# A change to a kernel

A Trainium2 kernel in Tile for eight cores. Each change is traced through the code before it is run; then its result is given, and at the end why.

## The reference

~~~python
import numpy as np
import jax
import jax.numpy as jnp
def _softmax(x, axis=-1):
    return jax.nn.softmax(x, axis=axis)
def _gelu(x):
    return jax.nn.gelu(x, approximate=True)
def _silu(x):
    return jax.nn.silu(x)
def _sigmoid(x):
    return jax.nn.sigmoid(x)
def _layernorm(x, axis=-1, eps=1e-5):
    m = jnp.mean(x, axis=axis, keepdims=True)
    v = jnp.var(x, axis=axis, keepdims=True)
    return (x - m) / jnp.sqrt(v + eps)
def _scatter_add(tgt, idx, src, axis=0):
    return tgt.at[idx].add(src)
def _segment_sum(src, seg, n):
    return jax.ops.segment_sum(src, seg, n)
kernel_name = 'mk_adj_resnorm_d2_adj_128_ea44a4'
def setup_float32(seed: int = 0):
    np.random.seed(seed)
    _w = jnp.asarray
    def _rec_inputs():
        import jax
        import jax.numpy as jnp
        _gk = jax.random.key(0)
        x = -0.000929 + 1 * jax.random.normal(jax.random.fold_in(_gk, 1), (8192, 128), jnp.float32)
        _w = (1.0 + jnp.arange(8192, dtype=jnp.float32)) ** -0.5
        _w = _w / _w.mean()
        _pij = jnp.clip(0.000976562 * _w[:, None] * _w[None, :], 0.0, 1.0)
        _a = jax.random.uniform(jax.random.fold_in(_gk, 2), (8192, 8192)) < _pij
        _a = jnp.logical_or(_a, jnp.swapaxes(_a, -1, -2))
        _a = jnp.logical_or(_a, jnp.eye(8192, dtype=bool))
        _af = _a.astype(jnp.float32)
        _af = _af * jax.random.uniform(jax.random.fold_in(_gk, 3), (8192, 8192), jnp.float32, 0.05, 5.41998)
        adj = _af
        return x, adj
    x, adj = _rec_inputs()
    def _L0_gnn_setup():
        import jax, jax.numpy as jnp
        import numpy as np
        IN_F, OUT_F = (128, 128)
        R, LEV, N = (2, 2, 8192)
        JD = (R - 1) * LEV + 1
        key = jax.random.key(0)
        ks = jax.random.split(key, 7)
        x = jax.random.normal(ks[0], (N, IN_F), dtype=jnp.float32)
        d_list = jax.random.uniform(ks[1], (JD, N), dtype=jnp.float32)
        U = jax.random.normal(ks[2], (N, N), dtype=jnp.float32)
        Vt = jax.random.normal(ks[3], (N, N), dtype=jnp.float32)
        bound = float(np.sqrt(6.0 / (IN_F + OUT_F)))
        weight = jax.random.uniform(ks[4], (IN_F, OUT_F), dtype=jnp.float32, minval=-bound, maxval=bound)
        filt = jax.random.uniform(ks[5], (JD, N), dtype=jnp.float32, minval=0.9, maxval=1.1)
        bias = jnp.zeros((OUT_F,), dtype=jnp.float32)
        return {'x': x, 'd_list': d_list, 'U': U, 'Vt': Vt, 'weight': weight, 'filt': filt, 'bias': bias}
    _L0_gnn_all = _L0_gnn_setup()
    _L0_gnn_in = {k: v for k, v in _L0_gnn_all.items() if k in ('d_list', 'weight', 'filt', 'bias', )}
    del _L0_gnn_all
    def _L1_gnn_setup():
        import jax, jax.numpy as jnp
        import numpy as np
        N, E, D = (8192, 8192, 128)
        key = jax.random.key(0)
        k1, k2 = jax.random.split(key)
        X = jax.random.normal(k1, (N, D), dtype=jnp.float32)
        H = jax.random.uniform(k2, (N, E), dtype=jnp.float32)
        return {'X': X, 'H': H}
    _L1_gnn_all = _L1_gnn_setup()
    _L1_gnn_in = {k: v for k, v in _L1_gnn_all.items() if k in ()}
    del _L1_gnn_all
    return {
        "x": x,
        "adj": adj,
        "L0_gnn_d_list": _L0_gnn_in["d_list"],
        "L0_gnn_weight": _L0_gnn_in["weight"],
        "L0_gnn_filt": _L0_gnn_in["filt"],
        "L0_gnn_bias": _L0_gnn_in["bias"],
    }
def reference_float32(x, adj, L0_gnn_d_list, L0_gnn_weight, L0_gnn_filt, L0_gnn_bias):
    import jax
    import jax.numpy as jnp
    def _L0_gnn_ref(x, d_list, U, Vt, weight, filt, bias):
        import jax, jax.numpy as jnp
        import numpy as np
        IN_F, OUT_F = (128, 128)
        R, LEV, N = (2, 2, 8192)
        JD = (R - 1) * LEV + 1
        xw = x @ weight
        Vxw = Vt @ xw
        scale = jnp.sum(d_list * filt * d_list, axis=0)
        out = U @ (scale[:, None] * Vxw)
        return out + bias
    def _L1_gnn_ref(X, H):
        import jax, jax.numpy as jnp
        import numpy as np
        N, E, D = (8192, 8192, 128)
        msg = jnp.matmul(H.T, X)
        inv_deg = 1.0 / H.sum(axis=0)
        inv_deg = jnp.where(jnp.isinf(inv_deg), 0.0, inv_deg)
        return msg * inv_deg[:, None]
    x = _layernorm(x + _L0_gnn_ref(x, L0_gnn_d_list, adj, adj, L0_gnn_weight, L0_gnn_filt, L0_gnn_bias), axis=-1)
    x = _layernorm(x + _L1_gnn_ref(x, adj), axis=-1)
    return x
_drawn_inputs = setup_float32
def setup_float32(seed=0):
    import zlib
    import numpy as np
    out = dict(_drawn_inputs(seed))
    spreads = {'L0_gnn_bias': (0.0, 0.1)}
    factors = {}
    for name, (base, spread) in spreads.items():
        noise = np.random.default_rng([zlib.crc32(name.encode()), seed]).standard_normal(out[name].shape)
        drawn = base * np.exp(spread * noise) if base else spread * noise
        out[name] = jnp.asarray(drawn.astype(out[name].dtype))
    for name, factor in factors.items():
        out[name] = (out[name] * factor).astype(out[name].dtype)
    return out
def setup_inputs():
    return {k: jnp.asarray(v).astype(jnp.bfloat16) for k, v in setup_float32(0).items()}
def reference(**inputs):
    out = reference_float32(**{k: v.astype(jnp.float32) for k, v in inputs.items()})
    return jax.tree.map(lambda v: v.astype(jnp.bfloat16), out)
~~~

## The kernel

This version passes the check below.

~~~python
import contextlib
import concourse.bass as bass
import concourse.tile as tile
from concourse import mybir
from concourse.replica_groups import get_cc_xor_peer_info
BF = mybir.dt.bfloat16
F32 = mybir.dt.float32
ALU = mybir.AluOpType
ACTF = mybir.ActivationFunctionType
GROUPS = [list(range(8))]
P = 128
KB = 1024
EPS = 1e-5
PEO = {mybir.EngineType.PE}
def input_shard_spec():
    ax = ("core_a", "core_b", "hbm")
    return {
        "x": (ax, None),
        "L0_gnn_d_list": (None, ax),
        "L0_gnn_filt": (None, ax),
    }
def kernel(tc, ins, outs):
    nc = tc.nc
    x, adj = ins["x"], ins["adj"]
    dl, fl = ins["L0_gnn_d_list"], ins["L0_gnn_filt"]
    w, bias = ins["L0_gnn_weight"], ins["L0_gnn_bias"]
    out = outs[0]
    sync_dep = mybir.DependencyInfo(mybir.DependencyClass.Sync, mybir.DependencyReason.DATA)
    with (
        tc.sbuf_pool(name="big", bufs=1) as big,
        tc.sbuf_pool(name="small", bufs=1) as sm,
        tc.psum_pool(name="ps", bufs=1) as pp,
    ):
        at = [big.tile([P, 32, P, 2], BF, name=f"at{k}", offset=16 * KB * k) for k in range(8)]
        xt = [big.tile([P, 8, 256], BF, name=f"xt{c}", offset=128 * KB + 4 * KB * c) for c in range(4)]
        NST = 5
        STG = 144 * KB
        z = [big.tile([P, 8, P], BF, name=f"z{k}", offset=164 * KB + 2 * KB * k) for k in range(8)]
        h = [big.tile([P, 8, 4, 130], BF, name=f"h{g}", offset=180 * KB + g * 8320) for g in range(2)]
        zl = [sm.tile([P, P], BF, name=f"zl{k}", tag="zl", bufs=2) for k in range(8)]
        hl = [sm.tile([P, 4, 130], BF, name=f"hl{g}") for g in range(2)]
        yt = [sm.tile([P, P], BF, name=f"yt{k}") for k in range(2)]
        wt = sm.tile([P, P], BF, name="wt")
        ones = sm.tile([1, P], BF, name="ones")
        zeros = sm.tile([1, P], BF, name="zeros")
        sT = sm.tile([P, 8], F32, name="sT")
        one3 = sm.tile([3, 1], F32, name="one3")
        xb = sm.tile([P, 8, P], F32, name="xb")
        epst = sm.tile([P, 1], F32, name="epst")
        warm = sm.tile([P, 1], F32, name="warm")
        LATE = 112 * KB
        dd = big.tile([3, 1024], BF, name="dd", offset=LATE)
        ff = big.tile([3, 1024], BF, name="ff", offset=LATE + 2 * KB)
        s3 = big.tile([3, 1024], F32, name="s3", offset=LATE + 3 * KB + 1024)
        bt = big.tile([1, P], BF, name="bt", offset=LATE + 8 * KB)
        bsb = big.tile([P, P], F32, name="bsb", offset=LATE + 8 * KB + 512)
        xo = big.tile([P, 4, 256], BF, name="xo", offset=LATE + 9 * KB)
        nc.scalar.dma_start(out=xo[:], in_=x[:, :].rearrange("(c p e) f -> p c (e f)", c=4, e=2))
        st0 = big.tile([P, 2048], BF, name="st0", offset=STG)
        for arm in tc.SwitchCoreId([mybir.EngineType.SP], n=128):
            r0 = 1024 * (arm.logical % 8)
            for d in (0, 2):
                nc.sync.dma_start(out=st0[32 * d : 32 * d + 64], in_=adj[r0 : r0 + 64, 2048 * d : 2048 * d + 4096].rearrange("(q e) (d j) -> e d q j", e=2, d=2)[0])
        nc.scalar.dma_start(out=dd[:], in_=dl[:, :])
        nc.scalar.dma_start(out=ff[:], in_=fl[:, :])
        nc.scalar.dma_start(out=wt[:], in_=w[:, :])
        nc.scalar.dma_start(out=bt[:], in_=bias[:].unsqueeze(0))
        pid = nc.sync.partition_id()
        apid = nc.scalar.partition_id()
        arow = adj[bass.ds(pid * 1024, 1024), :].rearrange("(c s q e) (d j) -> c e s d q j", c=4, s=4, q=32, e=2, d=4)
        acol = adj[:, bass.ds(pid * 1024, 1024)].rearrange("(r c p e) j -> c e p r j", r=8, c=4, p=P, e=2)
        ov = out[:, :].rearrange("(r c p e) f -> c p r (e f)", r=8, c=4, p=P, e=2)
        rows = []
        def throttle(d, q, n):
            if len(q) >= n:
                tc.add_manual_dep(d.ins, q[-n].ins.name, sync_dep, reason="throttle")
            q.append(d)
        def load_chunk(k):
            for c in range(4):
                if (k, c) == (0, 0):
                    nc.vector.tensor_tensor(s3[:], dd[:], ff[:], ALU.mult)
                    nc.vector.tensor_tensor(s3[:], s3[:], dd[:], ALU.mult)
                n = 4 * k + c
                st = big.tile([P, 2048], BF, name=f"st{n}", offset=STG + 4 * KB * (n % NST)) if n else st0
                for d in (0, 2) if n else ():
                    throttle(nc.sync.dma_start(out=st[32 * d : 32 * d + 64], in_=arow[k // 2, k % 2, c, d : d + 2]), rows, 4)
                nc.vector.transpose(
                    at[k][:].rearrange("p m i e -> p m (i e)").bitcast(F32)[:, :, 32 * c : 32 * c + 32],
                    st[:].bitcast(F32).rearrange("p (a m q) -> p m a q", a=2, q=16),
                )
        first = contextlib.ExitStack()
        cc = first.enter_context(tc.collective(replica_groups=GROUPS, shared_outs=[t[:] for t in xt + z], sems=12))
        with tc.manual_schedule(engines={mybir.EngineType.Pool}):
            nc.gpsimd.memset(epst[:], EPS)
            nc.gpsimd.memset(one3[:], 1.0)
            nc.gpsimd.memset(ones[:], 1.0)
            nc.gpsimd.memset(zeros[:], 0.0)
            for g in range(2):
                nc.gpsimd.memset(hl[g][:, :, 128:130], 1.0)
        wsb = big.tile([P, P], BF, name="wsb", offset=LATE + 14 * KB)
        nc.vector.memset(wsb[:], 0.0)
        order = contextlib.ExitStack()
        order.enter_context(tc.manual_schedule(engines=PEO | {mybir.EngineType.DVE}))
        load_chunk(0)
        def to_all(cc, pieces, sem, acquire):
            for arm in tc.SwitchCoreId([mybir.EngineType.Pool]):
                near, far = [], []
                for d in range(8):
                    to = get_cc_xor_peer_info(arm.logical, d, node_id_4=arm.node_id_4)
                    if to.peer_dma_mask == 0xFFFF:
                        near.append(to)
                    else:
                        far.append(to)
                        mask = to.peer_dma_mask
                def send(peers, engines):
                    moves = []
                    for src, dst in pieces:
                        ends = [bass.Dst(dst(arm.logical % 8), rid=to.peer_routing_id, pnc=to.peer_pid, write_sem=sem.sem) for to in peers]
                        moves.append(([src], ends))
                    return bass.RemoteDMATransfer(pieces=moves, dma_engine_mask=engines)
                cc.remote_dma_fused([send(far, mask), send(near, 0xFFFF ^ mask)])
                cc.wait_inc(sem, 64, acquire=[acquire])
        def spread(dst, src):
            return [(src[16 * a : 16 * a + 16], lambda r, a=a: dst[16 * r : 16 * r + 16, a]) for a in range(8)]
        for c in range(3):
            cc.remote_dma_broadcast_einops(xt[c][:], xo[:, c], remote_sem=cc.sems[8 + c], repeat="R (a q) f -> S (R q) a f", sizes={"q": 16})
            cc.wait_inc(cc.sems[8 + c], 16, acquire=[xt[c][:]])
        to_all(cc, spread(xt[3], xo[:, 3]), cc.sems[11], xt[3][:])
        ps2 = [pp.tile([P, 4, P], F32, name=f"ps2_{g}") for g in range(2)]
        py2 = pp.tile([P, 2, 512], F32, name="py2", tag="py", bufs=1)
        invs = [sm.tile([P, 2], F32, name=f"inv{g}") for g in range(4)]
        for t in invs:
            nc.gpsimd.memset(t[:], 0.0)
        ps3 = []
        def new_ps3(g):
            t = pp.tile([P, 2, 129], F32, name=f"ps3_{g}", tag=("py" if g == 3 else f"ps3_{g}"), bufs=1)
            nc.tensor.matmul(t[:].rearrange("p a b -> p (a b)"), zeros[:], zeros[:, 0:1].to_broadcast([1, 258]), start=True, stop=False, skip_group_check=True)
            ps3.append(t)
        def stage1(k, i, w=64):
            py = py2[:, k % 2, 0:P]
            for n in range(64):
                nc.tensor.matmul(
                    py[:, i : i + w],
                    xt[n // 16][:, n % 16 // 2, 128 * (n % 2) : 128 * (n % 2) + 128],
                    at[k][:, n // 2, i : i + w, n % 2],
                    start=(n == 0),
                    stop=(n == 63),
                )
            if i + w == P:
                nc.scalar.copy(yt[k % 2][:], py)
        last_zl = [None]
        def zmat(k, cc):
            pz = pp.tile([P, P], F32, name=f"pz{k}", tag="pz", bufs=1)
            nc.tensor.matmul(pz[:], yt[k % 2][:], wt[:], start=True, stop=True)
            last_zl[0] = nc.scalar.activation(zl[k][:], pz[:], ACTF.Copy, scale=sT[:, k : k + 1])
            to_all(cc, spread(z[k], zl[k]), cc.sems[k], z[k][:])
        def unit2(i, kz):
            for a in range(8):
                nc.tensor.matmul(
                    ps2[i // 4][:, i % 4, :],
                    at[i][:, 8 * (kz // 2) + a, :, kz % 2],
                    z[kz][:, a, :],
                    start=False,
                    stop=(kz == 7 and a == 7),
                    skip_group_check=True,
                )
        nc.scalar.activation(warm[:], epst[:], ACTF.Abs_reciprocal_sqrt)
        for k in range(1, 7):
            load_chunk(k)
        def warm_up(n):
            for i in range(n):
                nc.tensor.matmul(py2[:, 1], wsb[:], wsb[:, 0:1].to_broadcast([P, 512]), start=True, stop=True)
        warm_up(19)
        for g in range(3):
            new_ps3(g)
        for g in range(2):
            nc.tensor.matmul(ps2[g][:].rearrange("p a b -> p (a b)"), zeros[:], zeros[:, 0:1].to_broadcast([1, 512]), start=True, stop=False, skip_group_check=True)
        psT = pp.tile([P, 8], F32, name="psT", tag="pz", bufs=1)
        for k in range(8):
            o = 256 * (k // 2) + k % 2
            nc.tensor.matmul(psT[:, k : k + 1], s3[:, o : o + 255 : 2], one3[:], start=True, stop=True)
        nc.scalar.copy(sT[:], psT[:])
        warm_up(6)
        todo = []
        def units(n):
            todo.sort(key=lambda t: (t[0] // 4, t[1], t[0]))
            for u in todo[:n]:
                unit2(*u)
            del todo[:n]
        plan = [(0, 0, 0), (0, 1, 1), (0, 1, 3), (0, 1, 4), (1, 1, 3), (1, 1, 3), (1, 1, 3), (2, 1, 0)]
        for k in range(8):
            if k == 4:
                load_chunk(7)
            stage1(k, 0)
            units(plan[k][0])
            stage1(k, 64)
            todo += [(k, j) for j in range(k - 1)]
            if k == 1:
                todo += [(0, 0)]
            units(plan[k][1])
            zmat(k, cc)
            if k:
                todo += [(i, k - 1) for i in range(k + 1) if (i, k) != (0, 1)]
            units(plan[k][2])
            if k == 2:
                pb = pp.tile([P, P], F32, name="pb", tag="pz", bufs=1)
                nc.tensor.matmul(pb[:], ones[:], bt[:], start=True, stop=True)
                nc.scalar.copy(bsb[:], pb[:])
                nc.gpsimd.tensor_tensor(xb[:], xo[:].rearrange("p c (e f) -> p (c e) f", e=2), bsb[:].unsqueeze(1).to_broadcast([P, 8, P]), ALU.add)
        n0 = sum(1 for u in todo if u[0] < 4) + 8
        todo = todo[:n0] + [(i, 7) for i in range(4)] + todo[n0:] + [(i, 7) for i in range(4, 8)]
        for u in todo:
            unit2(*u)
        first.close()
        soff = [144 * KB, 128 * KB] + [16 * KB * k for k in range(6)]
        slab = {}
        def load_slab(k, r0, nr, c0, nc_, off):
            t = big.tile([P, nr, nc_], BF, name=f"slab{k}_{r0}_{c0}", offset=off)
            d = nc.sync.dma_start(out=t[:], in_=acol[k // 2, k % 2][:, r0 : r0 + nr, c0 : c0 + nc_])
            throttle(d, rows, 4)
            for r in range(nr):
                for blk in range(c0 // 128, (c0 + nc_) // 128):
                    cl = 256 * (blk // 2) - c0 + blk % 2
                    slab[k, r0 + r, blk] = t[:, r, cl : cl + 255 : 2]
        for k in range(6):
            step = 1 if k < 2 else 2
            for r in range(0, 8, step):
                r = (r + 4) % 8 if k == 0 else r
                load_slab(k, r, step, 0, 1024, soff[k] + 2 * KB * r)
        for g in range(4):
            for k in (6, 7):
                for r, n in {(6, 3): ((0, 4), (4, 4)), (7, 3): ((0, 4), (4, 3), (7, 1))}.get((k, g), ((0, 8),)):
                    load_slab(k, r, n, 256 * g, 256, soff[k] + 4 * KB * g + 512 * r)
        t1 = [big.tile([P, 4, P], F32, name=f"t1_{g}", offset=160 * KB + 2 * KB * g) for g in range(2)]
        h32 = [big.tile([P, 4, P], F32, name=f"h32_{g}", offset=LATE + 2 * KB * g) for g in range(2)]
        def ln(t, n, dst, nm):
            st6 = sm.tile([P, n, 6], F32, name=f"st6{nm}")
            mv = sm.tile([P, n, 2], F32, name=f"mv{nm}")
            rs = sm.tile([P, n], F32, name=f"rs{nm}")
            for q in range(n):
                nc.vector.bn_stats(st6[:, q, :], t[:, q, :])
            for q in range(n):
                nc.vector.bn_aggr(mv[:, q, :], st6[:, q, :])
            nc.scalar.activation(rs[:], mv[:, :, 1], ACTF.Abs_reciprocal_sqrt, bias=epst[:, 0:1])
            for q in range(n):
                nc.vector.tensor_scalar(dst(q), t[:, q, :], mv[:, q, 0:1], rs[:, q : q + 1], ALU.subtract, ALU.mult)
            return mv, rs
        with tc.collective(replica_groups=GROUPS, shared_outs=[t[:] for t in h], sems=2) as cc:
            norm = []
            for g in range(2):
                nc.vector.tensor_tensor(t1[g][:], ps2[g][:], xb[:, 4 * g : 4 * g + 4, :], ALU.add)
                mv, rs = ln(t1[g], 4, lambda q: hl[g][:, q, 0:128], f"a{g}")
                cc.remote_dma_broadcast_einops(h[g][:].rearrange("p r k f -> p r (k f)"), hl[g][:].rearrange("p k f -> p (k f)"), remote_sem=cc.sems[g], repeat="R p f -> S p R f")
                cc.wait_inc(cc.sems[g], 16, acquire=[h[g][:]])
                norm.append((mv, rs))
            for g, (mv, rs) in enumerate(norm):
                for q in range(4):
                    nc.gpsimd.tensor_scalar(h32[g][:, q, :], t1[g][:, q, :], mv[:, q, 0:1], rs[:, q : q + 1], ALU.subtract, ALU.mult)
        y = [big.tile([P, 2, P], F32, name=f"y{g}", offset=LATE + 8 * KB + KB * g) for g in range(4)]
        ob = [big.tile([P, 2, P], BF, name=f"ob{g}", offset=LATE + 12 * KB + 512 * g) for g in range(4)]
        og = [big.tile([P, 8, 256], BF, name=f"og{g}", offset=96 * KB + 4 * KB * g) for g in range(4)]
        with tc.collective(replica_groups=GROUPS, shared_outs=[t[:] for t in og], sems=4) as cc:
            new_ps3(3)
            def kt3(k, r, blks):
                for blk in blks:
                    nc.tensor.matmul(
                        ps3[blk // 2][:, blk % 2, :],
                        slab[k, r, blk],
                        h[k // 4][:, r, k % 4, 0:129],
                        start=False,
                        stop=(k == 7 and r == 7),
                        skip_group_check=True,
                    )
            kr = [(k, r) for k in range(8) for r in range(8)]
            whole = 44
            for k, r in kr[:whole]:
                kt3(k, r, range(8))
            rest = [(g, k, r) for g in range(4) for k, r in kr[whole:]]
            early = [u for u in rest if u[0] == 3 and u[1] < 6]
            rest = [u for u in rest if u not in early]
            at2 = rest.index((2, 7, 0))
            for g, k, r in rest[:at2] + early + rest[at2:]:
                kt3(k, r, (2 * g, 2 * g + 1))
            order.enter_context(tc.manual_schedule(engines={mybir.EngineType.Activation}))
            st6 = [[sm.tile([P, 6], F32, name=f"st6y{g}{q}") for q in range(2)] for g in range(4)]
            mv = [[sm.tile([P, 2], F32, name=f"mvy{g}{q}") for q in range(2)] for g in range(4)]
            rs = [[sm.tile([P, 1], F32, name=f"rsy{g}{q}") for q in range(2)] for g in range(4)]
            fin = [sm.tile([P, 2], mybir.dt.int32, name=f"fin{g}") for g in range(4)]
            rec = [sm.tile([P, 2], F32, name=f"rec{g}") for g in range(4)]
            def degrees(g):
                nc.vector.reciprocal(rec[g][:], ps3[g][:, :, 128])
                nc.vector.tensor_scalar(fin[g][:], rec[g][:], 0.0, 0.0, ALU.mult, ALU.is_equal)
                nc.vector.copy_predicated(invs[g][:], fin[g][:], rec[g][:])
            for g in range(4):
                degrees(g)
                yy = [y[g][:, q, :] for q in range(2)]
                oo = [ob[g][:, q, :] for q in range(2)]
                for q in range(2):
                    nc.vector.scalar_tensor_tensor(
                        yy[q], ps3[g][:, q, 0:128], invs[g][:, q : q + 1], h32[g // 2][:, 2 * (g % 2) + q, :], ALU.mult, ALU.add
                    )
                for q in range(2):
                    nc.vector.bn_stats(st6[g][q][:], yy[q])
                for q in range(2):
                    nc.vector.bn_aggr(mv[g][q][:], st6[g][q][:])
                    nc.scalar.activation(rs[g][q][:], mv[g][q][:, 1:2], ACTF.Abs_reciprocal_sqrt, bias=epst[:, 0:1])
                for q in range(2):
                    nc.vector.tensor_scalar(oo[q], yy[q], mv[g][q][:, 0:1], rs[g][q][:], ALU.subtract, ALU.mult)
                nc.scalar.dma_start(out=ov[g][:, 0], in_=ob[g][:].rearrange("p a f -> p (a f)"), cond=apid == 0)
            for arm in tc.SwitchCoreId([mybir.EngineType.Pool]):
                rank = arm.logical % 8
                to = get_cc_xor_peer_info(arm.logical, rank, node_id_4=arm.node_id_4)
                if rank:
                    for g, q, n in ((0, 0, 2), (1, 0, 2), (2, 0, 2), (3, 0, 1), (3, 1, 1)):
                        cc.remote_dma(
                            og[g][:, rank, 128 * q : 128 * q + 128 * n],
                            ob[g][:, q : q + n].rearrange("p a f -> p (a f)"),
                            remote_sem=cc.sems[g],
                            pid=to.peer_pid,
                            routing_id=to.peer_routing_id,
                            dma_engine_mask=to.peer_dma_mask,
                        )
                else:
                    cc.wait_entry_barrier(synchronizes=[t[:] for t in og])
                    n = sum(get_cc_xor_peer_info(arm.logical + r, r, node_id_4=arm.node_id_4).peer_dma_mask.bit_count() for r in range(1, 8))
                    for g in range(4):
                        cc.wait_inc(cc.sems[g], n if g < 3 else 2 * n, acquire=[og[g][:]])
            for g in range(4):
                nc.sync.dma_start(out=ov[g][:, 1:8], in_=og[g][:, 1:8], cond=pid == 0)
        order.close()
~~~

## The check

Each version is built for the chip and then run in the instruction-level simulator with its race detector on. The run must end, and the outputs must be finite and agree with the reference within bounds. A version can fail by a data race, a semaphore race, a deadlock, NaN or inf, wrong values, a read of memory that it has not written, or a refusal by the build. The simulator fills memory that was never written with NaN and refuses most reads of bytes that still belong to an earlier tile. Tile gives a tile its slot at its first write; tiles of one tag take their slots in the order in which the code first writes them, while other ready work may be reordered; a deadlock over slots is found when the kernel is built.

## Change 1, to the kernel above

~~~diff
--- before.py
+++ after.py
@@ -122,10 +122,11 @@
                 cc.wait_inc(sem, 64, acquire=[acquire])
         def spread(dst, src):
             return [(src[16 * a : 16 * a + 16], lambda r, a=a: dst[16 * r : 16 * r + 16, a]) for a in range(8)]
-        for c in range(3):
+        for c in range(2):
             cc.remote_dma_broadcast_einops(xt[c][:], xo[:, c], remote_sem=cc.sems[8 + c], repeat="R (a q) f -> S (R q) a f", sizes={"q": 16})
             cc.wait_inc(cc.sems[8 + c], 16, acquire=[xt[c][:]])
-        to_all(cc, spread(xt[3], xo[:, 3]), cc.sems[11], xt[3][:])
+        for c in (2, 3):
+            to_all(cc, spread(xt[c], xo[:, c]), cc.sems[8 + c], xt[c][:])
         ps2 = [pp.tile([P, 4, P], F32, name=f"ps2_{g}") for g in range(2)]
         py2 = pp.tile([P, 2, 512], F32, name="py2", tag="py", bufs=1)
         invs = [sm.tile([P, 2], F32, name=f"inv{g}") for g in range(4)]
@@ -136,17 +137,18 @@
             t = pp.tile([P, 2, 129], F32, name=f"ps3_{g}", tag=("py" if g == 3 else f"ps3_{g}"), bufs=1)
             nc.tensor.matmul(t[:].rearrange("p a b -> p (a b)"), zeros[:], zeros[:, 0:1].to_broadcast([1, 258]), start=True, stop=False, skip_group_check=True)
             ps3.append(t)
-        def stage1(k, i, w=64):
+        def stage1(k, i, w=64, n0=0, n1=64):
             py = py2[:, k % 2, 0:P]
-            for n in range(64):
+            for n in range(n0, n1):
                 nc.tensor.matmul(
                     py[:, i : i + w],
                     xt[n // 16][:, n % 16 // 2, 128 * (n % 2) : 128 * (n % 2) + 128],
                     at[k][:, n // 2, i : i + w, n % 2],
                     start=(n == 0),
                     stop=(n == 63),
+                    skip_group_check=True,
                 )
-            if i + w == P:
+            if i + w == P and n1 == 64:
                 nc.scalar.copy(yt[k % 2][:], py)
         last_zl = [None]
         def zmat(k, cc):
@@ -180,7 +182,7 @@
             o = 256 * (k // 2) + k % 2
             nc.tensor.matmul(psT[:, k : k + 1], s3[:, o : o + 255 : 2], one3[:], start=True, stop=True)
         nc.scalar.copy(sT[:], psT[:])
-        warm_up(6)
+        warm_up(14)
         todo = []
         def units(n):
             todo.sort(key=lambda t: (t[0] // 4, t[1], t[0]))
@@ -191,9 +193,14 @@
         for k in range(8):
             if k == 4:
                 load_chunk(7)
-            stage1(k, 0)
-            units(plan[k][0])
-            stage1(k, 64)
+            if k == 0:
+                for n in ((0, 32), (32, 48), (48, 64)):
+                    stage1(k, 0, 64, *n)
+                    stage1(k, 64, 64, *n)
+            else:
+                stage1(k, 0)
+                units(plan[k][0])
+                stage1(k, 64)
             todo += [(k, j) for j in range(k - 1)]
             if k == 1:
                 todo += [(0, 0)]
~~~

### Trace

1. The hunks, in order.
 - `for c in range(3)` becomes `range(2)`: xt[0] and xt[1] keep the broadcast on sems 8 and 9.
 - `for c in (2, 3): to_all(...)`: xt[2] moves to the fused send on `cc.sems[10]`; xt[3] stays on sems[11].
 - `stage1` gains `n0`, `n1` and `skip_group_check=True`; the copy to `yt` is gated on `n1 == 64`. It touches py2 (tag "py"), xt, at[k] and yt.
 - `warm_up(6)` becomes `warm_up(14)`: more matmuls into py2[:, 1].
 - For k = 0 the two stage1 calls become six: n ranges 0-32, 32-48 and 48-64, each for columns 0-63 and then 64-127.

2. Transfer of xt[2]: does the new path fill the same bytes? The broadcast pattern "R (a q) f -> S (R q) a f" puts source partition 16a+q of rank R at destination partition 16R+q, index a. `spread` gives source `src[16*a : 16*a+16]` and destination `dst[16*r : 16*r+16, a]` with r = `arm.logical % 8`. For a=0, r=0: partitions 0-15 to partitions 0-15, index 0. For a=3, r=5: 48-63 to 80-95, index 3. For a=7, r=7: 112-127 to 112-127, index 7. The layouts agree. Source `xo[:, 2]` is [128, 256], so each piece is [16, 256] on both sides. xo is written by the scalar DMA before any read.

3. Semaphore of xt[2]: can a wait be met by another increment? `cc.sems[8 + c]` gives 10 for c=2 and 11 for c=3; zmat uses 0-7 and the broadcasts use 8 and 9. All twelve of `sems=12` are in use, each by one transfer. `cc.wait_inc(sem, 64, acquire=[acquire])` expects 64 from a transfer of eight pieces to eight peers, the same shape on sems[10] as on sems[11]. `acquire=[xt[2][:]]` covers the tile that stage1 reads. This closes.

4. Pool order: could the extra fused send block? Pool issues broadcast 0, its wait, broadcast 1, its wait, then the sends for 2 and 3. Every core runs the same sequence, and each send reads only xo, which no later Pool operation produces. No cycle appears.

5. `warm_up(14)`: each trip writes `py2[:, 1]`, 512 fp32, one full bank, with start and stop both True, from wsb. wsb was set by `nc.vector.memset(wsb[:], 0.0)`. It lies at 112+14 = 126 KiB, inside at[7] (112-128 KiB), but at[7] is first written by `load_chunk(7)` at k = 4, after these reads in PE program order. Stage1 for k=1 opens bank 1 with a start, which replaces the zeros. This closes.

6. The copy's gate: with k=0 the last call is `stage1(0, 64, 64, 48, 64)`, where i+w = 128 and n1 = 64, so exactly one copy is issued, after all six calls. For k ≥ 1 the default n1=64 keeps the second call's copy. The dropped `units(plan[0][0])` had count 0.

7. PSUM for k=0: where do the six calls land? `py = py2[:, k % 2, 0:P]` is partitions 0-127, bank 0 of py2, columns 0-127. py2 is [P, 2, 512] fp32, 2 KiB per index, so columns 0-63 and 64-127 share one bank and all four quadrants. PE is under `manual_schedule`, so program order holds, and the PSUM page of the Trainium skill states that matmuls start and complete in program order.

8. Do both halves keep their partial sums when interleaved? Trip by trip for bank 0:
 - Call 1, (i=0, n 0-31): n=0 has `start=(n == 0)` True and clears the bank's bits, overwrites columns 0-63 and sets their bits. n=1 to 31 add. Columns 0-63 hold the sum over n = 0-31.
 - Call 2, (i=64, n 0-31): n=0 again has start True. The Trainium skill's PSUM page says such a matmul clears the written bits over the whole 2 KiB bank on the quadrants written, whichever columns it writes, while leaving data. So the bits of columns 0-63 become clear; bits of 64-127 are set. n=1 to 31 add in 64-127.
 - Call 3, (i=0, n 32-47): n=32 has start False, and the bits of columns 0-63 are clear, so it overwrites. The sum over n = 0-31 is gone. n=33 to 47 add.
 - Call 4, (i=64, n 32-47): bits set, adds properly.
 - Calls 5 and 6: both add.
 Final state: columns 64-127 hold all 64 terms; columns 0-63 hold only n = 32-63.

9. Would anything stop this earlier? The simulator's group check on interleaved groups is switched off by the added `skip_group_check=True`. No NaN arises: the overwrite leaves finite sums. Before the change, the column 0-63 group had finished all 64 terms before the second start, and a clear leaves data alone; for k ≥ 1 that order remains, so only k=0 is harmed.

10. Size of the damage: n = 0-31 reads `xt[n // 16]`, xt[0] and xt[1], that is half of the nodes of every rank. py columns 0-63 become 64 rows of z[0] per core, 512 of 8192 nodes, each missing half of its neighbours, for many of them the diagonal weight too (up to 5.42). The weight bound of 0.153 over 128 features makes xw of order 1, so errors in z are of order 1 and more. `unit2(i, 0)` multiplies z[0] into every output block; these are k=0 rows of every core, core 0's hub nodes included, so many rows of the first layer shift before layernorm, which does not remove them. This is far above bf16 rounding.

11. Weighing: transfers, semaphores, slots and gates close. The lost half-sum in step 8 follows from fixed PE order and happens on every schedule, raises no error, and stays finite. The forecast is a run that ends with wrong values.

Verdict before the run: it gives wrong values (chance of passing: 3 in 100).

### Result

The version gave wrong values.

~~~text
AssertionError: relative error 2.794608e-01 > 2e-2
assert 0.2794607902322479 < 0.02
~~~

## Trying a fix

Step 8 found it: the second `start=(n == 0)` in bank 0 loses the `n = 0-31` sum of columns 0-63, hence relative error 2.794608e-01 against 2e-2. One repair is to open the bank once; only `k == 0` interleaves halves, and full-width calls keep the three-range split.

~~~diff
--- before.py
+++ after.py
@@ -196,6 +196,5 @@
             if k == 0:
                 for n in ((0, 32), (32, 48), (48, 64)):
-                    stage1(k, 0, 64, *n)
-                    stage1(k, 64, 64, *n)
+                    stage1(k, 0, P, *n)
             else:
                 stage1(k, 0)
~~~

Each `k == 0` matmul now covers columns 0-127, so one start at `n == 0` opens both halves and the other 63 add. With `i + w == P`, only the range ending at 64 issues the copy. The new cost is that the first matmul waits for all four transposes of `at[0]`, which come earlier in DVE order and wait for no matmul. The remaining risk is a hidden fault in the `xt[2]` send, which looks small. Chance of passing: 95 in 100.

The patched version passed the check.

The pass confirms that the repeated start in bank 0 was the fault and that the moved `xt[2]` transfer, `warm_up(14)` and the three ranges work together; none was tested alone, and the patched version was not run on a chip. The patch cures the fault. It gives up starting columns 0-63 of `k == 0` before the last two transposes of `at[0]`. Making the start depend on `i == 0` as well was another place to mend.

## Why change 1 failed

By the PSUM page of the Trainium skill, a matmul with its start flag clears the written bits, not the data, over the whole 2 KiB bank on the quadrants it writes. Before the change, each half finished its terms before the other half started, so the clear cost nothing. A chip would be harmed too: the skill page reports this as measured on trn2, with no error raised (this kernel on a chip: not run).

The trace in hindsight. The forecast was right, and step 8 decided it. Step 4 is false where it says Pool issues "broadcast 0, its wait, broadcast 1, its wait": `cc.wait_inc` by default executes nothing and holds no engine; later accesses to the acquired buffer wait for the count. Its finding of no cycle stands, since the run reached the comparison. Step 5 is wrong to order the write of at[7] by "PE program order": `load_chunk` writes it with `nc.vector.transpose`, and Tile makes that first write wait for the last use of wsb on the shared bytes; its conclusion stands. The run of the patched version settles the doubts of steps 2 to 6 for the simulator: that version keeps the moved transfer, the gate and `warm_up(14)`. Step 10 estimated the damage only roughly, but it was right that it would be far above rounding.

To carry over. When a change splits an accumulation so that two column ranges of one PSUM bank alternate, check that no second start on those quadrants falls between a range's first and last matmul; disjoint columns do not protect the earlier partial sum.
